# A change to a kernel

A Trainium2 kernel in raw Bass. Each change is traced through the code before it is run; then its result is given, and at the end why.

## The inputs

From the reference program:

~~~python
kernel_name = 'mk_decoder_preln_d1_seqx_r8_6deb45'
~~~

The reference program's inputs, by name, type and shape:

~~~text
x: float32 [4, 256, 256]
itok_BxS_13_99985: int32 [4, 256]
ctx_2048: float32 [4, 256, 256]
L0_attn_conv_w: float32 [3, 256, 192]
L0_attn_conv_b: float32 [192]
L0_attn_wq: float32 [64, 8, 64]
L0_attn_bq: float32 [8, 64]
L0_attn_wk: float32 [64, 8, 64]
L0_attn_bk: float32 [8, 64]
L0_attn_wv: float32 [64, 8, 64]
L0_attn_bv: float32 [8, 64]
L0_attn_wo: float32 [8, 64, 64]
L0_attn_bo: float32 [64]
L0_attn_proj_w: float32 [64, 256]
L0_attn_proj_b: float32 [256]
L0_ffn_W_up: float32 [1024, 256]
L0_ffn_W_gate: float32 [1024, 256]
L0_ffn_W_down: float32 [256, 1024]
~~~

## The kernel

This version passes the check below. Parts that the changes do not touch are left out, as marked.

~~~python
from contextlib import ExitStack
import concourse.bass as bass
from concourse import mybir
ALU = mybir.AluOpType
ACT = mybir.ActivationFunctionType
AX = mybir.AxisListType
F32 = mybir.dt.float32
F16 = mybir.dt.float16
I32 = mybir.dt.int32
U32 = mybir.dt.uint32
ADD_ALL = bass.bass_isa.ReduceOp.add
ABSMAX_ALL = bass.bass_isa.ReduceOp.absmax
P = 128
B, S, D = 4, 256, 256
TAPS = 3
W = 64
H = 8
BLK = 16
E = 4
FE = 1024
PER_EXPERT = 12500 // E
LN_EPS = 1e-5
Q_EPS = 1e-8
NEG = -1e9
EXPONENT = 0x7F800000
HALVES = 2
TILES = 4
NT = 512
NB = NT // BLK
LAG = 3
HID = 4
CHUNKS = 8
NX = HALVES * CHUNKS
MAGIC = 0x5F3759DF
CONV = 6 * TAPS
W1 = W + 1
def plan_banks(uses):
    count, readers, out = {}, {}, {}
    for name, bank, read_by in uses:
        out[name] = (bank, count.get(bank, 0) + 1, readers.get(bank, []))
        count[bank] = count.get(bank, 0) + 1
        readers[bank] = read_by
    return out
def decoder_kernel(nc, x, ids, ctx_w, conv_w, conv_b, wq, bq, wk, bk, wv, bv, wo, bo,
                   proj_w, proj_b, w_up, w_gate, w_down, out):
    stack = ExitStack()
    with stack:
        def sb(name, shape, dt=F32):
            return stack.enter_context(nc.sbuf_tensor(name, shape, dt))
        def sem(name):
            return stack.enter_context(nc.semaphore(name))
# ... lines 52 to 96 left out
        wsum = sb("wsum", [P, 3])
# ... lines 98 to 100 left out
        q_sb = sb("q_sb", [P, B * S])
        k_sb = sb("k_sb", [W, B * S])
        vT_sb = sb("vT_sb", [P, B * S])
        k_hi = sb("k_hi", [W1, B * S], F16)
        k_lo = sb("k_lo", [W1, B * S], F16)
        t_hi_st = sb("t_hi_st", [P, 2 * NB * P], F16)
        t_lo_st = sb("t_lo_st", [P, 2 * NB * P], F16)
        t_hi = t_hi_st[0:W1, :].rearrange("p (b h q) -> p b h q", h=H, q=BLK)
        t_lo = t_lo_st[0:W1, :].rearrange("p (b h q) -> p b h q", h=H, q=BLK)
        s_sb = sb("s_sb", [P, HALVES, NB, BLK])
        smax = sb("smax", [P, HALVES, NB])
# ... lines 112 to 115 left out
        v_bd = sb("v_bd", [P, 8, 4, 2, W])
        hm_hi = [None, None]
        hm_lo = [None, None]
        hm_hi[0] = t_lo_st[:, 0:4096].rearrange("p (e c n) -> p e c n", e=E, c=2)
        hm_lo[0] = t_lo_st[:, 4096:8192].rearrange("p (e c n) -> p e c n", e=E, c=2)
# ... lines 121 to 135 left out
        bank = [stack.enter_context(nc.psum_tensor(f"bank{i}", [P, 512], F32)) for i in range(8)]
        names = ["wmax", "pow_w", "inv_w", "w_scale", "w_back", "bound", "bound1", "pow_b", "inv_b", "one_k", "amax", "pow_a", "inv_a", "t_ab", "t_scale",
                 "f_ab", "f_scale", "cmax", "pow_c", "inv_c", "c_scale", "silu_x", "hid_x", "c2", "y_x",
                 "m0", "m1", "m2", "h0", "h1", "h2", "n0", "n1", "n2", "silu_f", "inv_u", "hid_f",
                 "sg", "y_f", "kb"]
        col = {n: sc[:, i:i + 1] for i, n in enumerate(names)}
# ... lines 142 to 147 left out
        mxs = sem("mxs")
        allm = sem("allm")
        scal = sem("scal")
        xb_ready = sem("xb_ready")
        wT_ready = sem("wT_ready")
        A_ready = sem("A_ready")
        G_ready = sem("G_ready")
        yb_ready = sem("yb_ready")
        dve_ln = sem("dve_ln")
        ln_seed = sem("ln_seed")
        newton = sem("newton")
        ln_done = sem("ln_done")
        xT_ready = sem("xT_ready")
        xlo_ready = sem("xlo_ready")
        wabs_ready = sem("wabs_ready")
        whi_ready = sem("whi_ready")
        wlo_ready = sem("wlo_ready")
        kv_ready = sem("kv_ready")
        q_ready = sem("q_ready")
        khi_ready = sem("khi_ready")
        klo_ready = sem("klo_ready")
        vtok_ready = sem("vtok_ready")
        vbd_ready = sem("vbd_ready")
        thi_ready = sem("thi_ready")
        tlo_ready = sem("tlo_ready")
        sm = sem("sm")
        exp_ready = sem("exp_ready")
        p_ready = sem("p_ready")
        pT_ready = sem("pT_ready")
        u_ready = sem("u_ready")
        y_ready = sem("y_ready")
        x1_ready = sem("x1_ready")
        chi_ready = sem("chi_ready")
        clo_ready = sem("clo_ready")
        mask_ready = sem("mask_ready")
        tlow_ready = sem("tlow_ready")
        tern_ready = sem("tern_ready")
        ffT_ready = sem("ffT_ready")
# ... lines 186 to 194 left out
        stored = sem("stored")
        down_used = sem("down_used")
        down_done = sem("down_done")
        root_steps = sem("root_steps")
        dve_set = sem("dve_set")
        mlo0_ready = sem("mlo0_ready")
        def read_t(h, i):
            return [(thi_ready, H * h + i + 1), (tlo_ready, H * h + i + 1)]
        def ln_uses(which, h, first):
            k = HALVES * (which - 2) + h
            return [((f"tr{which}", h, c), first + c, [(hhi_ready, 2 * k + c + 1), (hlo_ready, 2 * k + c + 1)])
                    for c in range(2)]
        FF = [("up", 0), ("up", 1), ("gate", 0), ("gate", 1), ("down", 0), ("down", 1)]
        uses = [("wqT", 0, [(wT_ready, 1)]), ("wkT", 1, [(wT_ready, 3)])]
        uses += [(("tr1", 0, c), 6 + c, [(xT_ready, c + 1), (xlo_ready, c + 1)]) for c in range(2)]
        uses += [(("kv", 0), 2, [(kv_ready, 2)]), ("A0", 3, [(A_ready, 1)]), ("A1", 4, [(A_ready, 2)])]
        uses += [(("tr1", 1, c), 6 + c, [(xT_ready, c + 3), (xlo_ready, c + 3)]) for c in range(2)]
        uses += [("wvT", 0, [(wT_ready, 6)]), (("q", 0), 1, [(q_ready, 1)]),
                 ("wsum", 6, [(scal, WMEAN)]), ("G", 5, [(G_ready, 2)]),
                 (("v", 0), 0, [(vtok_ready, 1)])]
        uses += [(("t", 0, i), 3 + i % 4, read_t(0, i)) for i in range(H)]
        uses += [(("ctx", e), 1 + e, [(chi_ready, e + 1), (clo_ready, e + 1)]) for e in range(2)]
        uses += [(("kv", 1), 7, [(kv_ready, 4)]), (("q", 1), 0, [(q_ready, 2)]), (("s", 0), 2, [(sm, 1)]),
                 (("v", 1), 1, [(vtok_ready, 2)])]
        uses += [(("t", 1, i), 3 + i % 4, read_t(1, i)) for i in range(H)]
        uses += [("yb", 7, [(yb_ready, 1)]), (("pT", 0), 0, [(pT_ready, 1)])]
        uses += [(("u", 0, i), (2, 0)[i % 2], [(u_ready, i + 1)]) for i in range(TILES)]
        uses += [(("ff", i), 3 + i, [(ffT_ready, i + 1)]) for i in (0, 1)]
        uses += [(("s", 1), 2, [(sm, 6)]), (("y", 0), 7, [(y_ready, 1)])]
        uses += [(("proj", 0, n), n, [(x1_ready, n + 1)]) for n in range(2)]
        uses += [(("ff", i), 3 + i, [(ffT_ready, i + 1)]) for i in (2, 3, 4)]
        uses += [(("ff", 5), 3, [(ffT_ready, 6)])]
        uses += [(("ctx", e), e - 2, [(chi_ready, e + 1), (clo_ready, e + 1)]) for e in (2, 3)]
        uses += [(("pT", 1), 2, [(pT_ready, 2)])]
        uses += [(("u", 1, i), (4, 5, 6, 2)[i], [(u_ready, TILES + i + 1)]) for i in range(TILES)]
        uses += [(("tr2", 0, c), (3, 7)[c], [(hhi_ready, c + 1), (hlo_ready, c + 1)]) for c in range(2)]
        uses += [(("y", 1), 4, [(y_ready, 2)])]
# ... lines 232 to 248 left out
        def filled(eng, name):
            b, n, _ = plan[name]
            eng.wait_ge(written[b], n)
            return bank[b]
        def down_read(eng, k):
            if k % CHUNKS == CHUNKS - 1:
                filled(eng, ("down", k // CHUNKS, 1))
            else:
                eng.wait_ge(down_done, (CHUNKS - 1) * (k // CHUNKS) + k % CHUNKS + 1)
        block = stack.enter_context(nc.Block())
        @block.sync
        def _(sp):
# ... lines 261 to 267 left out
            sp.dma_start(wv_sb[0:W, :], wv.rearrange("d h k -> d (h k)")).then_inc(dma["wv"], 16)
            sp.dma_start(wv_sb[W:W1, :], bv.rearrange("h k -> (h k)").unsqueeze(0)).then_inc(dma["wv"], 16)
            sp.dma_start(convb_sb[:, 0:1], conv_b[W:3 * W].unsqueeze(1)).then_inc(dma["convb"], 16)
            sp.dma_start(convb_sb[0:W, 1:2], conv_b[0:W].unsqueeze(1)).then_inc(dma["convb"], 16)
# ... lines 272 to 305 left out
        def _(pool):
            built = 0
            def const(ins):
                nonlocal built
                built += 1
                ins.then_inc(consts, 1)
                pool.wait_ge(consts, built)
            const(nc.gpsimd.memset(ident[:, :], 0.0))
            const(nc.gpsimd.affine_select(out=ident[:, :], in_=ident[:, :], compare_op=ALU.not_equal, fill=1.0,
                                          base=0, pattern=[[-1, P]], channel_multiplier=1))
            const(nc.gpsimd.memset(key_ok[:, :, :], 1.0))
            const(nc.gpsimd.affine_select(out=key_ok[:, :, :], in_=key_ok[:, :, :], compare_op=ALU.is_ge, fill=0.0,
                                          base=0, pattern=[[-BLK, H], [-1, BLK]], channel_multiplier=1))
            const(nc.gpsimd.affine_select(out=key_ok[:, :, :], in_=key_ok[:, :, :], compare_op=ALU.is_ge, fill=0.0,
                                          base=BLK - 1, pattern=[[BLK, H], [0, BLK]], channel_multiplier=-1))
            const(nc.gpsimd.memset(blkmask[:, :], 1.0))
            const(nc.gpsimd.affine_select(out=blkmask[:, :], in_=blkmask[:, :], compare_op=ALU.is_ge, fill=0.0,
                                          base=0, pattern=[[-BLK, 8]], channel_multiplier=1))
            const(nc.gpsimd.affine_select(out=blkmask[:, :], in_=blkmask[:, :], compare_op=ALU.is_ge, fill=0.0,
                                          base=BLK - 1, pattern=[[BLK, 8]], channel_multiplier=-1))
            const(nc.gpsimd.tensor_copy(ident16[:, :], ident[:, :]))
            pool.wait_ge(wabs_ready, 1)
            nc.gpsimd.partition_all_reduce(allmax[:, 4:5], maxes[:, 4:5], P, ABSMAX_ALL).then_inc(allm, 1)
            pool.wait_ge(allm, 1)
            const(nc.gpsimd.memset(q_sb[W:P, :], 0.0))
            const(nc.gpsimd.memset(q_sb[W:W1, :], 1.0))
            const(nc.gpsimd.memset(G_sb[:, :, :, :], 0.0))
            const(nc.gpsimd.memset(k_lo[W:W1, :], 0.0))
            steps = 0
            def inverse_root(k):
                nonlocal steps
                tiles = slice(TILES * (k % 2), TILES * (k % 2 + 1))
                v, y, a = (root[:, j, tiles] for j in range(3))
                pool.wait_ge(ln_seed, 3 * (k + 1))
                def step(ins):
                    nonlocal steps
                    steps += 1
                    ins.then_inc(newton, 1)
                    if steps % NEWTON:
                        pool.wait_ge(newton, steps)
                for n in range(3):
                    step(nc.gpsimd.tensor_tensor(a, y, y, ALU.mult))
                    step(nc.gpsimd.tensor_tensor(a, a, v, ALU.mult))
                    step(nc.gpsimd.tensor_scalar(a, a, -0.5, 1.5, ALU.mult, ALU.add))
                    step(nc.gpsimd.tensor_tensor(y if n < 2 else rstd[:, tiles], y, a, ALU.mult))
            inverse_root(1)
            pool.wait_ge(mxs, 2)
            nc.gpsimd.partition_all_reduce(allmax[:, 0:2], maxes[:, 0:2], P, ABSMAX_ALL).then_inc(allm, 1)
            pool.wait_ge(mxs, 3)
            nc.gpsimd.partition_all_reduce(allmax[:, 3:4], maxes[:, 3:4], P, ABSMAX_ALL).then_inc(allm, 1)
            def spread_v(h):
                m = blkmask[:, :].rearrange("p (b c) -> p c b", b=2).unsqueeze(3).to_broadcast([P, 4, 2, W])
                pool.wait_ge(vtok_ready, h + 1)
                for i in range(TILES):
                    for b in range(2):
                        v = v_tok[:, h, i, :].unsqueeze(1).to_broadcast([P, 4, W])
                        nc.gpsimd.tensor_tensor(v_bd[:, TILES * h + i, :, b, :], v, m[:, :, b, :],
                                                ALU.mult).then_inc(vbd_ready, 1)
            def negative(i):
                w_nat = (up_nat, gate_nat, down_nat)[i]
                pool.wait_ge(scal, TERN)
                nc.gpsimd.tensor_scalar(tern[:, i, :], w_nat[:, :, :].rearrange("p a b -> p (a b)"),
                                        col[f"n{i}"], None, ALU.is_lt).then_inc(tlow_ready, 1)
            negative(0)
            pool.wait_ge(mxs, 4)
            nc.gpsimd.partition_all_reduce(allmax[:, 2:3], maxes[:, 2:3], P, ABSMAX_ALL).then_inc(allm, 1)
            negative(1)
            pool.wait_ge(ln_done, 8)
            spread_v(0)
            negative(2)
            pool.wait_ge(dma["projb"], 16)
            pool.wait_ge(dma["x"], 16 * 8)
            for h in range(HALVES):
                tiles = slice(TILES * h, TILES * (h + 1))
                nc.gpsimd.tensor_tensor(x_sb[:, tiles, :], x_sb[:, tiles, :],
                                        projb_sb[:, :].unsqueeze(1).to_broadcast([P, TILES, D]),
                                        ALU.add).then_inc(xb_ready, 1)
            spread_v(1)
            def mask_low(h):
                half = slice(NT * h, NT * (h + 1))
                pool.wait_ge(hlo_ready, 2 * h + 2)
                for e in range(1, E):
                    for c in range(2):
                        nc.gpsimd.tensor_tensor(hm_lo[h][:, e, c, :], hT_lo[:, c, half], mask[:, e, half],
                                                ALU.mult).then_inc(mlo_ready, 1)
            pool.wait_ge(mask_ready, 6)
            mask_low(0)
            inverse_root(3)
            pool.wait_ge(tern_ready, 2)
            mask_low(1)
            inverse_root(4)
            inverse_root(5)
        @block.scalar
        def _(act):
            for name, dst, wsrc, bsrc in (("wq", wq_sb, wq, bq), ("wk", wk_sb, wk, bk)):
                act.dma_start(dst[0:W, :], wsrc.rearrange("d h k -> d (h k)")).then_inc(dma[name], 16)
                act.dma_start(dst[W:W1, :], bsrc.rearrange("h k -> (h k)").unsqueeze(0)).then_inc(dma[name], 16)
                if name == "wq":
                    act.wait_ge(dve_set, 1)
# ... lines 405 to 408 left out
            def features(h):
                for c in range(2):
                    src = filled(act, ("tr1", h, c))[:, :].rearrange("p (n s) -> p n s", n=2)
                    nc.scalar.activation(xT_hi[:, c, 2 * h:2 * h + 2, 2:], src, ACT.Copy,
                                         scale=2048.0).then_inc(xT_ready, 1)
            def abs_sum(i):
                name, w_nat = (("up", up_nat), ("gate", gate_nat), ("down", down_nat))[i]
                act.wait_ge(dma[name], 16)
                nc.scalar.activation(tern[:, i, :], w_nat[:, :, :].rearrange("p a b -> p (a b)"), ACT.Abs,
                                     accum_out=wsum[:, i:i + 1]).then_inc(acc_w, 1)
            def keys_values(h):
                half = slice(NT * h, NT * (h + 1))
                src = filled(act, ("kv", h))
                nc.scalar.activation(k_sb[:, half], src[0:W, :], ACT.Identity,
                                     bias=convb_sb[0:W, 0:1], scale=col["w_back"][0:W]).then_inc(kv_ready, 1)
                nc.scalar.activation(vT_sb[W:P, half], src[W:P, :], ACT.Identity,
                                     bias=convb_sb[W:P, 0:1], scale=col["w_back"][W:P]).then_inc(kv_ready, 1)
            def key_high(h):
                half = slice(NT * h, NT * (h + 1))
                act.wait_ge(kv_ready, 2 * h + 1)
                nc.scalar.activation(k_hi[0:W, half], k_sb[:, half], ACT.Copy,
                                     scale=col["one_k"][0:W]).then_inc(khi_ready, 1)
            def queries(h):
                src = filled(act, ("q", h))
                nc.scalar.activation(q_sb[0:W, NT * h:NT * (h + 1)], src[0:W, :], ACT.Identity,
                                     bias=convb_sb[0:W, 1:2], scale=col["w_back"][0:W]).then_inc(q_ready, 1)
            def value_tokens(h):
                src = filled(act, ("v", h))
                nc.scalar.activation(v_tok[:, h, :, :], src[:, 0:TILES * W].rearrange("p (i w) -> p i w", w=W),
                                     ACT.Copy).then_inc(vtok_ready, 1)
            def t_high(h, heads):
                for i in heads:
                    src = filled(act, ("t", h, i))[0:W1, :].rearrange("p (b q) -> p b q", q=BLK)
                    nc.scalar.activation(t_hi[:, NB * h:NB * (h + 1), i, :], src, ACT.Copy,
                                         scale=col["t_scale"][0:W1]).then_inc(thi_ready, 1)
            def softmax_exp(h):
                act.wait_ge(sm, 5 * h + 3)
                nc.scalar.activation(s_sb[:, h], s_sb[:, h], ACT.Exp).then_inc(exp_ready, 1)
            def transposed_p(h):
                src = filled(act, ("pT", h))
                nc.scalar.activation(pT_sb[:, h], src[:, :].rearrange("p (i m) -> p i m", m=P),
                                     ACT.Copy).then_inc(pT_ready, 1)
            def mixed_values(h, i):
                if h and i == 0:
                    filled(act, ("y", h - 1))
                src = filled(act, ("u", h, i))[:, :].rearrange("p (c h q) -> p h c q", c=4, h=H)
                nc.scalar.activation(u_sb[:, :, 64 * i:64 * i + 64].rearrange("p h (c q) -> p h c q", c=4),
                                     src, ACT.Copy).then_inc(u_ready, 1)
            def heads_out(h):
                src = filled(act, ("y", h))
                nc.scalar.activation(y_sb[:, h], src[:, 0:NT // 2], ACT.Identity, bias=ybias[:, :]).then_inc(y_ready, 1)
            def ctx_high(e):
                src = filled(act, ("ctx", e))[:, :].rearrange("p (c r) -> p c r", c=2)
                nc.scalar.activation(ctxT_hi[:, :, e, :], src, ACT.Copy, scale=col["c_scale"]).then_inc(chi_ready, 1)
            def ff_evac(i):
                name, j = FF[i]
                src = filled(act, ("ff", i))[:, :].bitcast(F16)
                dst = {"up": upT, "gate": gateT}.get(name)
                dst = dst[:, j, :] if dst is not None else downT[:, 4 * j:4 * j + 4, :]
                if name == "down":
                    src = src.rearrange("p (c d) -> p c d", d=D)
                nc.scalar.activation(dst, src, ACT.Copy).then_inc(ffT_ready, 1)
            act.wait_ge(scal, W_SCALE)
            nc.scalar.activation(convw_hi[:, :, :, :], convw_sb[:, :, :, :], ACT.Copy,
                                 scale=col["w_scale"]).then_inc(whi_ready, 1)
            features(0)
            abs_sum(0)
            src = filled(act, "wqT")[:, 0:4 * W1].rearrange("p (i w) -> p i w", w=W1)
            nc.scalar.activation(wqT[:, :, :], src, ACT.Copy).then_inc(wT_ready, 1)
            act.wait_ge(dve_set, 7)
            src = filled(act, "wkT")[:, 0:4 * W1].rearrange("p (i w) -> p i w", w=W1)
            for s in range(2):
                rows = slice(W * s, W * s + W)
                nc.scalar.activation(wkT[rows, :, s, :], src[rows], ACT.Copy).then_inc(wT_ready, 1)
            abs_sum(1)
            act.wait_ge(dma["convb"], 32)
            act.wait_ge(scal, W_BACK)
            keys_values(0)
            for j in range(2):
                src = filled(act, f"A{j}")[0:W1, 0:4 * W1].rearrange("p (i w) -> p i w", w=W1)
                nc.scalar.activation(A_sb[0:W1, 4 * j:4 * j + 4, :], src, ACT.Copy).then_inc(A_ready, 1)
            src = filled(act, "wvT")[:, 0:4 * W1].rearrange("p (i w) -> p i w", w=W1)
            for s in range(2):
                nc.scalar.activation(wvT[:, :, s, :], src[:, :, 0:W], ACT.Copy).then_inc(wT_ready, 1)
            nc.scalar.activation(bvT[:, :], src[:, :, W], ACT.Copy).then_inc(wT_ready, 1)
            queries(0)
            features(1)
            abs_sum(2)
            act.wait_ge(consts, CONSTS)
            src = filled(act, "G")[:, :].rearrange("p (h w) -> p h w", w=W)
            for s in range(2):
                rows = slice(W * s, W * s + W)
                nc.scalar.activation(G_sb[rows, :, s, :], src[rows], ACT.Copy).then_inc(G_ready, 1)
            value_tokens(0)
            act.wait_ge(scal, T_SCALE)
            nc.scalar.activation(k_hi[W:W1, :], q_sb[W:W1, :], ACT.Copy, scale=col["one_k"][W:W1]).then_inc(khi_ready, 1)
            key_high(0)
            t_high(0, range(0, 4))
            act.wait_ge(scal, C_SCALE)
            for e in range(4):
                t_high(0, (4 + e,))
                if e < 2:
                    ctx_high(e)
                if e == 2:
                    keys_values(1)
            key_high(1)
            queries(1)
            value_tokens(1)
            t_high(1, range(0, 3))
            softmax_exp(0)
            for i in range(3, H):
                t_high(1, (i,))
                if i == 6:
                    transposed_p(0)
            for i in range(TILES):
                mixed_values(0, i)
# ... lines 525 to 537 left out
            def ln_high(which, h):
                if which == 3:
                    act.wait_ge(mhi_ready, E * (h + 1))
                for c in range(2):
                    src = filled(act, (f"tr{which}", h, c))
                    nc.scalar.activation(hT_hi[:, c, NT * h:NT * (h + 1)], src[:, :], ACT.Copy,
                                         scale=2048.0).then_inc(hhi_ready, 1)
            def hid_high(k):
                act.wait_ge(hid_ready, k + 1)
                if k >= HID:
                    down_read(act, k - HID)
                nc.scalar.activation(hid_hi[:, k % HID, :], hid[:, k % HID, :], ACT.Copy).then_inc(hidhi_ready, 1)
            ln_high(2, 0)
            nc.scalar.activation(table[:, 1:2], ones[:, 0:1], ACT.Silu)
            heads_out(1)
            for k in range(2 * NX):
                if k == NX:
                    act.wait_ge(scal, TERN)
                src = filled(act, ("up", k))
                if k >= 2:
                    act.wait_ge(hid_ready, k - 1)
                nc.scalar.activation(silu_sb[:, k % 2, :], src[:, :], ACT.Silu,
                                     scale=col["silu_x" if k < NX else "silu_f"]).then_inc(silu_ready, 1)
                if k:
                    hid_high(k - 1)
# ... lines 563 to 573 left out
        def _(dve):
# ... lines 575 to 581 left out
            def stats_of(k, x_of):
                for i in range(TILES):
                    T = TILES * (k % 2) + i
                    nc.vector.bn_stats(stats[:, T, :], x_of[:, T, :]).then_inc(dve_ln, 1)
            def moments(k):
                tiles = slice(TILES * (k % 2), TILES * (k % 2 + 1))
                for i in range(TILES):
                    T = TILES * (k % 2) + i
# ... lines 590 to 602 left out
            def inverse_root(k):
                nonlocal roots
                tiles = slice(0, TILES)
                v, z, a = (root[:, j, tiles] for j in range(3))
                def step(ins):
                    nonlocal roots
                    roots += 1
                    ins.then_inc(root_steps, 1)
                    dve.wait_ge(root_steps, roots)
# ... lines 612 to 626 left out
            def normalise(k, x_of):
                if k in POOL_ROOTS:
                    dve.wait_ge(newton, NEWTON * (POOL_ROOTS.index(k) + 1))
                else:
                    inverse_root(k)
                if k >= 2:
                    for c in range(2):
                        filled(dve, (f"tr{k // 2}", k % 2, c))
                for i in range(TILES):
                    T = TILES * (k % 2) + i
                    nc.vector.tensor_scalar(ln_sb[:, T, :], x_of[:, T, :], mv[:, T, 0:1], rstd[:, T:T + 1],
                                            ALU.subtract, ALU.mult).then_inc(ln_done, 1)
            step = 0
            def scalar(*steps):
                nonlocal step
                for ins in steps:
                    ins.then_inc(scal, 1)
                    step += 1
                dve.wait_ge(scal, step)
            ts = nc.vector.tensor_scalar
            def w_step(i):
                nonlocal step
                if i == 0:
                    dve.wait_ge(allm, 1)
                    ins = ts(col["wmax"], allmax[:, 4:5], 1e-30, None, ALU.max)
                else:
                    dve.wait_ge(scal, i)
                if i == 1:
                    ins = nc.vector.tensor_single_scalar(col["pow_w"].bitcast(U32), col["wmax"].bitcast(U32),
# ... lines 656 to 658 left out
                elif i == 3:
                    ins = ts(col["w_scale"], col["inv_w"], 2.0 ** 14, None, ALU.mult)
                ins.then_inc(scal, 1)
                step += 1
            def features_low(h):
                for c in range(2):
                    src = filled(dve, ("tr1", h, c))[:, :].rearrange("p (n s) -> p n s", n=2)
                    dve.wait_ge(xT_ready, 2 * h + c + 1)
                    nc.vector.scalar_tensor_tensor(xT_lo[:, c, 2 * h:2 * h + 2, 2:], src, 2048.0,
                                                   xT_hi[:, c, 2 * h:2 * h + 2, 2:], ALU.mult,
                                                   ALU.subtract).then_inc(xlo_ready, 1)
# ... lines 670 to 672 left out
            normalise(0, x_nat)
            assert step == W_SCALE
            dve.wait_ge(dma["n1"], 16)
            stats_of(1, x_nat)
            dve.wait_ge(whi_ready, 1)
            nc.vector.scalar_tensor_tensor(convw_lo[:, :, :, :], convw_sb[:, :, :, :], col["w_scale"],
                                           convw_hi[:, :, :, :], ALU.mult, ALU.subtract).then_inc(wlo_ready, 1)
            features_low(0)
            moments(1)
            scalar(ts(col["w_back"], col["pow_w"], 2.0 ** -25, None, ALU.mult))
            assert step == W_BACK
            nc.vector.tensor_reduce(maxes[:, 0:1], convw_sb[:, :, :, :].rearrange("p a b c -> p (a b c)"), AX.X,
                                    ALU.max, apply_absolute_value=True).then_inc(mxs, 1)
            dve.wait_ge(dma["convb"], 32)
            nc.vector.tensor_reduce(maxes[:, 1:2], convb_sb[:, :], AX.X, ALU.max,
                                    apply_absolute_value=True).then_inc(mxs, 1)
            normalise(1, x_nat)
            dve.wait_ge(A_ready, 2)
            nc.vector.tensor_reduce(maxes[:, 3:4], A_sb[:, :, :].rearrange("p h w -> p (h w)"), AX.X, ALU.max,
                                    apply_absolute_value=True).then_inc(mxs, 1)
            dve.wait_ge(allm, 2)
            bound = float(TAPS * D)
            scalar(nc.vector.scalar_tensor_tensor(col["bound"], allmax[:, 0:1], bound, allmax[:, 1:2],
                                                  ALU.mult, ALU.add))
            scalar(nc.vector.tensor_scalar_add(col["bound1"], col["bound"], 1.0))
            scalar(nc.vector.tensor_single_scalar(col["pow_b"].bitcast(U32), col["bound1"].bitcast(U32), EXPONENT,
                                                  ALU.bitwise_and))
            scalar(nc.vector.reciprocal(col["inv_b"], col["pow_b"]))
            scalar(ts(col["one_k"], col["inv_b"], 2.0 ** 14, None, ALU.mult))
            dve.wait_ge(allm, 3)
            scalar(ts(col["amax"], allmax[:, 3:4], 1e-30, None, ALU.max))
            scalar(nc.vector.tensor_single_scalar(col["pow_a"].bitcast(U32), col["amax"].bitcast(U32), EXPONENT,
                                                  ALU.bitwise_and))
            scalar(nc.vector.reciprocal(col["inv_a"], col["pow_a"]))
            scalar(ts(col["t_scale"], col["inv_a"], col["inv_b"], 2.0 ** 6, ALU.mult, ALU.mult))
            assert step == T_SCALE
            features_low(1)
            scalar(ts(col["f_ab"], col["pow_a"], col["pow_b"], 2.0 ** -23, ALU.mult, ALU.mult))
            scalar(ts(col["f_scale"], col["f_ab"], col["pow_b"], None, ALU.mult))
            scalar(nc.vector.tensor_reduce(causal[:, :], key_ok[:, :, :].rearrange("p h k -> p k h"), AX.X, ALU.add))
            scalar(ts(causal[:, :], causal[:, :], 1.0, -NEG, ALU.subtract, ALU.mult))
            src = filled(dve, "wsum")
            scalar(*(ts(col[f"m{i}"], src[:, i:i + 1], 1.0 / (FE * D), Q_EPS, ALU.mult, ALU.add) for i in range(3)))
            assert step == WMEAN
            scalar(*(ts(col[f"n{i}"], col[f"m{i}"], -0.5, None, ALU.mult) for i in range(3)))
            scalar(*(ts(col[f"h{i}"], col[f"m{i}"], 0.5, None, ALU.mult) for i in range(3)))
            assert step == TERN
            scalar(ts(col["silu_f"], col["m0"], 2.0 ** -11, None, ALU.mult),
                   nc.vector.reciprocal(col["inv_u"], col["m0"]),
                   ts(col["sg"], col["m0"], col["m1"], 2.0, ALU.mult, ALU.mult))
            scalar(ts(col["hid_f"], col["inv_u"], 2.0 ** -12, None, ALU.mult),
                   ts(col["y_f"], col["sg"], col["m2"], None, ALU.mult))
            def key_low(h):
                half = slice(NT * h, NT * (h + 1))
                dve.wait_ge(khi_ready, h + 2)
                nc.vector.scalar_tensor_tensor(k_lo[0:W, half], k_sb[:, half], col["one_k"][0:W], k_hi[0:W, half],
                                               ALU.mult, ALU.subtract).then_inc(klo_ready, 1)
            def t_low(h, heads):
                for i in heads:
                    src = filled(dve, ("t", h, i))[0:W1, :].rearrange("p (b q) -> p b q", q=BLK)
                    dve.wait_ge(thi_ready, H * h + i + 1)
                    nc.vector.scalar_tensor_tensor(t_lo[:, NB * h:NB * (h + 1), i, :], src, col["t_scale"][0:W1],
                                                   t_hi[:, NB * h:NB * (h + 1), i, :], ALU.mult,
                                                   ALU.subtract).then_inc(tlo_ready, 1)
            def softmax_in(h):
                src = filled(dve, ("s", h))[:, :].rearrange("p (b k) -> p b k", k=BLK)
                nc.vector.scalar_tensor_tensor(s_sb[:, h], src, col["f_scale"],
                                               causal[:, :].unsqueeze(1).to_broadcast([P, NB, BLK]),
                                               ALU.mult, ALU.add).then_inc(sm, 1)
                dve.wait_ge(sm, 5 * h + 1)
                nc.vector.tensor_reduce(smax[:, h], s_sb[:, h], AX.X, ALU.max).then_inc(sm, 1)
                dve.wait_ge(sm, 5 * h + 2)
                nc.vector.tensor_tensor(s_sb[:, h], s_sb[:, h], smax[:, h].unsqueeze(2).to_broadcast([P, NB, BLK]),
                                        ALU.subtract).then_inc(sm, 1)
            def softmax_out(h):
                dve.wait_ge(exp_ready, h + 1)
                nc.vector.tensor_reduce(ssum[:, h], s_sb[:, h], AX.X, ALU.add).then_inc(sm, 1)
                dve.wait_ge(sm, 5 * h + 4)
                nc.vector.reciprocal(rsum[:, h], ssum[:, h]).then_inc(sm, 1)
                dve.wait_ge(sm, 5 * h + 5)
                nc.vector.tensor_tensor(s_sb[:, h], s_sb[:, h], rsum[:, h].unsqueeze(2).to_broadcast([P, NB, BLK]),
                                        ALU.mult).then_inc(p_ready, 1)
            def ctx_low(e):
                dve.wait_ge(chi_ready, e + 1)
                src = filled(dve, ("ctx", e))[:, :].rearrange("p (c r) -> p c r", c=2)
                nc.vector.scalar_tensor_tensor(ctxT_lo[:, :, e, :], src, col["c_scale"], ctxT_hi[:, :, e, :],
                                               ALU.mult, ALU.subtract).then_inc(clo_ready, 1)
            def ternary(i):
                w_nat = (up_nat, gate_nat, down_nat)[i]
                dve.wait_ge(tlow_ready, i + 1)
                nc.vector.scalar_tensor_tensor(tern[:, i, :], w_nat[:, :, :].rearrange("p a b -> p (a b)"),
                                               col[f"h{i}"], tern[:, i, :], ALU.is_gt,
                                               ALU.subtract).then_inc(tern_ready, 1)
# ... lines 766 to 770 left out
            t_low(0, range(2, 4))
            dve.wait_ge(allm, 4)
            scalar(ts(col["cmax"], allmax[:, 2:3], 1e-12, None, ALU.max))
            scalar(nc.vector.tensor_single_scalar(col["pow_c"].bitcast(U32), col["cmax"].bitcast(U32), EXPONENT,
                                                  ALU.bitwise_and))
            scalar(nc.vector.reciprocal(col["inv_c"], col["pow_c"]))
            scalar(ts(col["c_scale"], col["inv_c"], 2.0 ** 14, None, ALU.mult))
            assert step == C_SCALE
            scalar(ts(col["silu_x"], col["pow_c"], 2.0 ** -25, None, ALU.mult))
            scalar(ts(col["hid_x"], col["inv_c"], 2.0 ** -28, None, ALU.mult))
            scalar(ts(col["c2"], col["pow_c"], col["pow_c"], 2.0 ** -11, ALU.mult, ALU.mult))
            scalar(ts(col["y_x"], col["c2"], col["pow_c"], None, ALU.mult))
            assert step == SCALARS
            t_low(0, range(4, 5))
            for e in range(2):
# ... lines 786 to 802 left out
            for e in range(1, E):
                ts(mask[:, e, :], ids_sb[:, :], float(e * PER_EXPERT), None, ALU.is_ge).then_inc(mask_ready, 1)
            dve.wait_ge(mask_ready, 1)
            ts(mask[:, 0, :], mask[:, 1, :], -1.0, 1.0, ALU.mult, ALU.add).then_inc(mask_ready, 1)
# ... lines 807 to 811 left out
            def add_attention(h):
                for n in range(2):
                    src = filled(dve, ("proj", h, n))[:, :].rearrange("p (b d) -> p b d", b=2)
                    tiles = slice(TILES * h + 2 * n, TILES * h + 2 * n + 2)
                    nc.vector.tensor_tensor(x_sb[:, tiles, :], src, x_sb[:, tiles, :], ALU.add).then_inc(x1_ready, 1)
                dve.wait_ge(x1_ready, 2 * h + 2)
# ... lines 818 to 825 left out
            def ln_low(which, h):
                if which == 3:
                    dve.wait_ge(mlo_ready, MLO * (h + 1))
                k = HALVES * (which - 2) + h
                for c in range(2):
                    src = filled(dve, (f"tr{which}", h, c))
                    dve.wait_ge(hhi_ready, 2 * k + c + 1)
                    nc.vector.scalar_tensor_tensor(hT_lo[:, c, NT * h:NT * (h + 1)], src[:, :], 2048.0,
                                                   hT_hi[:, c, NT * h:NT * (h + 1)], ALU.mult,
                                                   ALU.subtract).then_inc(hlo_ready, 1)
            def masked(dst, src, h, e):
                half = slice(NT * h, NT * (h + 1))
                return nc.vector.tensor_tensor(dst[h][:, e, :, :], src[:, :, half],
                                               mask[:, e, half].unsqueeze(1).to_broadcast([P, 2, NT]), ALU.mult)
            def mask_high(h, e):
                dve.wait_ge(hhi_ready, 2 * h + 2)
                masked(hm_hi, hT_hi, h, e).then_inc(mhi_ready, 1)
            def mask_low(h):
                dve.wait_ge(hlo_ready, 2 * h + 2)
                masked(hm_lo, hT_lo, h, 0).then_inc(mlo0_ready, 1)
            def hid_low(k):
                dve.wait_ge(hidhi_ready, k + 1)
                nc.vector.tensor_tensor(hid_lo[:, k % HID, :], hid[:, k % HID, :], hid_hi[:, k % HID, :],
                                        ALU.subtract).then_inc(hidlo_ready, 1)
            def add_down(n):
                for i in range(TILES):
                    src = filled(dve, ("down", n, i // 2))[:, D * (i % 2):D * (i % 2) + D]
                    T = TILES * (n % 2) + i
                    nc.vector.scalar_tensor_tensor(x_sb[:, T, :], src, col["y_x" if n < 2 else "y_f"],
                                                   x_sb[:, T, :], ALU.mult, ALU.add).then_inc(down_used, 1)
# ... lines 856 to 902 left out
        def _(pe):
            def begin(name):
                b, _, readers = plan[name]
                for s, v in readers:
                    pe.wait_ge(s, v)
                return bank[b]
            def end(name, ins):
                ins.then_inc(written[plan[name][0]], 1)
            mm = nc.tensor.matmul
            pe.wait_ge(consts, 2)
            def weight_transposes(name, w_sb):
                o = begin(name + "T")
                pe.wait_ge(dma[name], 32)
                for i in range(4):
                    last = nc.tensor.transpose(o[:, W1 * i:W1 * i + W1], w_sb[:, P * i:P * i + P], ident[0:W1, 0:W1])
                end(name + "T", last)
            def transposes(which, h):
                o = [begin((f"tr{which}", h, c)) for c in range(2)]
                for i in range(TILES):
                    pe.wait_ge(ln_done, 8 * (which - 1) + TILES * h + i + 1)
                    for c in range(2):
                        last = nc.tensor.transpose(o[c][:, P * i:P * i + P],
                                                   ln_sb[:, TILES * h + i, P * c:P * c + P], ident[:, :])
                        if i == TILES - 1:
                            end((f"tr{which}", h, c), last)
            def score_weights():
                pe.wait_ge(wT_ready, 3)
                for j in range(2):
                    o = begin(f"A{j}")
                    for i in range(2):
                        last = mm(o[0:W1, 2 * W1 * i:2 * W1 * (i + 1)], wqT[:, 2 * j + i, :],
                                  wkT[:, 2 * j + i, :, :].rearrange("p s w -> p (s w)"), start=True, stop=True)
                    end(f"A{j}", last)
            def value_weights():
                pe.wait_ge(wT_ready, 6)
                o = begin("G")
                pe.wait_ge(dma["wo"], 32)
                for i in range(4):
                    last = mm(o[:, P * i:P * i + P], wvT[:, i, :, :].rearrange("p s w -> p (s w)"),
                              wo_sb[:, i, :, :].rearrange("p s w -> p (s w)"), start=True, stop=True)
                end("G", last)
            def head_bias():
                o = begin("yb")
                for s in range(2):
                    for i in range(4):
                        for g in range(2):
                            last = mm(o[W * s:W * s + W, 0:1], wo_sb[:, i, g, :], bvT[:, i:i + 1],
                                      start=(i == 0 and g == 0), stop=(i == 3 and g == 1))
                end("yb", last)
            def conv(name, h, part=range(CONV)):
                if part[0] == 0:
                    begin((name, h))
                o = bank[plan[(name, h)][0]]
                cols = slice(W, 3 * W) if name == "kv" else slice(0, W)
                m = P if name == "kv" else W
                for i in part:
                    product, c, tap = i // (2 * TAPS), i // TAPS % 2, i % TAPS
                    w, xs = ((convw_hi, xT_hi), (convw_lo, xT_hi), (convw_hi, xT_lo))[product]
                    if i == 0:
                        pe.wait_ge(whi_ready, 1)
                    if product == 1:
                        pe.wait_ge(wlo_ready, 1)
                    if tap == 0 and product != 1:
                        pe.wait_ge(xlo_ready if product else xT_ready, 2 * h + c + 1)
                    last = mm(o[0:m, :].rearrange("p (n s) -> p n s", n=2), w[:, tap, c, cols],
                              xs[:, c, 2 * h:2 * h + 2, tap:tap + S],
                              start=(i == 0), stop=(i == CONV - 1))
                if part[-1] == CONV - 1:
                    end((name, h), last)
            def value_tokens(h):
                o = begin(("v", h))
                pe.wait_ge(kv_ready, 2 * h + 2)
                for i in range(TILES):
                    last = nc.tensor.transpose(o[:, W * i:W * i + W],
                                               vT_sb[W:P, NT * h + P * i:NT * h + P * (i + 1)], ident[W:P, W:P])
                end(("v", h), last)
            def t_product(h, i):
                if i == 0:
                    pe.wait_ge(consts, CONSTS)
                    pe.wait_ge(A_ready, 2)
                    pe.wait_ge(q_ready, h + 1)
                o = begin(("t", h, i))
                end(("t", h, i), mm(o[0:W1, :], A_sb[:, i, :], q_sb[:, NT * h:NT * (h + 1)], start=True, stop=True))
            def scores(h, blocks):
                o = bank[plan[("s", h)][0]]
                if blocks[0] == 0:
                    begin(("s", h))
                    pe.wait_ge(klo_ready, h + 1)
                    pe.wait_ge(tlo_ready, H * (h + 1))
                for j in blocks:
                    g = NB * h + j
                    cols = slice(BLK * g, BLK * (g + 1))
                    th = t_hi[:, g, :, :].rearrange("p h q -> p (h q)")
                    tl = t_lo[:, g, :, :].rearrange("p h q -> p (h q)")
                    d = o[:, BLK * j:BLK * (j + 1)]
                    mm(d, th, k_hi[:, cols], start=True, stop=False)
                    mm(d, th, k_lo[:, cols], start=False, stop=False)
                    last = mm(d, tl, k_hi[:, cols], start=False, stop=True)
                if blocks[-1] == NB - 1:
                    end(("s", h), last)
            def transposed_p(h):
                o = begin(("pT", h))
                pe.wait_ge(p_ready, h + 1)
                for i in range(TILES):
                    last = nc.tensor.transpose(o[:, P * i:P * i + P],
                                               s_sb[:, h, 8 * i:8 * i + 8, :].rearrange("p b k -> p (b k)"), ident[:, :])
                end(("pT", h), last)
            def mixed_values(h, i):
                pe.wait_ge(pT_ready, h + 1)
                o = begin(("u", h, i))
                pe.wait_ge(vbd_ready, 2 * (TILES * h + i + 1))
                for c in range(4):
                    last = mm(o[:, P * c:P * c + P],
                              v_bd[:, TILES * h + i, c, :, :].rearrange("p b w -> p (b w)"),
                              pT_sb[:, h, i, :], start=True, stop=True)
                end(("u", h, i), last)
            def heads_out(h):
                pe.wait_ge(G_ready, 2)
                o = begin(("y", h))
                pe.wait_ge(u_ready, TILES * (h + 1))
                for i in range(H):
                    last = mm(o[:, 0:NT // 2], G_sb[:, i, :, :].rearrange("p b w -> p (b w)"), u_sb[:, i, :],
                              start=(i == 0), stop=(i == H - 1))
                end(("y", h), last)
            def project(h):
                pe.wait_ge(y_ready, h + 1)
                pe.wait_ge(dma["proj"], 32)
                for n in range(2):
                    o = begin(("proj", h, n))
                    end(("proj", h, n), mm(o[:, :], y_sb[:, h, P * n:P * n + P],
                                           proj_sb[:, :, :].rearrange("p b d -> p (b d)"), start=True, stop=True))
# ... lines 1034 to 1048 left out
            def ctx_transposes(e):
                o = begin(("ctx", e))
                pe.wait_ge(dma["ctx"], 16)
                for c in range(2):
                    for r in range(2):
                        last = nc.tensor.transpose(o[:, D * c + P * r:D * c + P * r + P],
                                                   ctx_nat[:, e, r, P * c:P * c + P], ident[:, :])
                end(("ctx", e), last)
            def warm_up(n):
                for i in range(n):
                    mm(bank[5][:, 0:P], ones[:, :], ones[:, :], start=True, stop=True)
            pe.wait_ge(dve_set, 6)
            warm_up(WARM[0])
            weight_transposes("wq", wq_sb)
            weight_transposes("wk", wk_sb)
            warm_up(WARM[1])
            transposes(1, 0)
            warm_up(WARM[2])
            conv("kv", 0)
            score_weights()
            weight_transposes("wv", wv_sb)
            conv("q", 0)
            transposes(1, 1)
            value_weights()
            value_tokens(0)
            o = begin("wsum")
            pe.wait_ge(acc_w, 3)
            end("wsum", mm(o[:, 0:3], ones[:, :], wsum[:, :], start=True, stop=True))
            for i in range(H):
                t_product(0, i)
                if i < 6:
                    conv("kv", 1, range(3 * i, 3 * i + 3))
                if i in (4, 5):
                    ctx_transposes(i - 4)
            conv("q", 1)
            scores(0, range(0, 8))
            value_tokens(1)
            t_product(1, 0)
            scores(0, range(8, 16))
            for i in range(1, H):
                t_product(1, i)
                if i < 3:
                    scores(0, range(8 * i + 8, 8 * i + 16))
                if i == 5:
                    head_bias()
                if i == 6:
                    transposed_p(0)
            for i in range(TILES):
                mixed_values(0, i)
# ... lines 1098 to 1169 left out
                if k < 2 * NX:
                    up(k)
                if k == 0:
                    project(1)
                if k >= LAG:
                    down(k - LAG)
                if k == TR2:
                    transposes(2, 1)
                if k in (TR3, TR3 + CHUNKS):
                    transposes(3, (k - TR3) // CHUNKS)
TR2 = 5
TR3 = 14
WARM = (12, 5, 3)
POOL_ROOTS = (1, 3, 4, 5)
NEWTON = 12
MLO = 6
W_SCALE = 4
W_BACK = 5
T_SCALE = 14
WMEAN = 21
TERN = 27
C_SCALE = 36
SCALARS = 40
CONSTS = 13
_INS = [("x", "x"), ("ids", "itok_BxS_13_99985"), ("ctx", "ctx_2048"), ("conv_w", "L0_attn_conv_w"),
        ("conv_b", "L0_attn_conv_b"), ("wq", "L0_attn_wq"), ("bq", "L0_attn_bq"), ("wk", "L0_attn_wk"),
        ("bk", "L0_attn_bk"), ("wv", "L0_attn_wv"), ("bv", "L0_attn_bv"), ("wo", "L0_attn_wo"),
        ("bo", "L0_attn_bo"), ("proj_w", "L0_attn_proj_w"), ("proj_b", "L0_attn_proj_b"),
        ("w_up", "L0_ffn_W_up"), ("w_gate", "L0_ffn_W_gate"), ("w_down", "L0_ffn_W_down")]
def kernel(**inputs):
    import numpy as _np
    import concourse.bacc as _bacc
    from concourse import mybir as _mybir
    from concourse.bass_utils import run_bass_kernel_spmd as _run
    nc = _bacc.Bacc("TRN2", target_bir_lowering=False, num_devices=1)
    arrays, args = {}, []
    for short, name in _INS:
        a = _np.ascontiguousarray(inputs[name])
        arrays[f"in_{short}_dram"] = a
        args.append(nc.dram_tensor(f"in_{short}_dram", a.shape, _mybir.dt.from_np(a.dtype), kind="ExternalInput").ap())
    result = nc.dram_tensor("out_dram", (B, S, D), F32, kind="ExternalOutput").ap()
# ... lines 1211 to 1214 left out
~~~

## The check

Each version is built for the chip and then run in the instruction-level simulator with its race detector on. The run must end, and the outputs must be finite and agree with the reference within bounds. A version can fail by a data race, a semaphore race, a deadlock, NaN or inf, wrong values, a read of memory that it has not written, or a refusal by the build. The simulator fills memory that was never written with NaN and refuses most reads of bytes that still belong to an earlier tile.

## Change 1, to the kernel above

~~~diff
--- before.py
+++ after.py
@@ -164,6 +164,7 @@
         wlo_ready = sem("wlo_ready")
         kv_ready = sem("kv_ready")
         q_ready = sem("q_ready")
+        row_ready = sem("row_ready")
         khi_ready = sem("khi_ready")
         klo_ready = sem("klo_ready")
         vtok_ready = sem("vtok_ready")
@@ -210,7 +211,7 @@
         uses += [(("kv", 0), 2, [(kv_ready, 2)]), ("A0", 3, [(A_ready, 1)]), ("A1", 4, [(A_ready, 2)])]
         uses += [(("tr1", 1, c), 6 + c, [(xT_ready, c + 3), (xlo_ready, c + 3)]) for c in range(2)]
         uses += [("wvT", 0, [(wT_ready, 6)]), (("q", 0), 1, [(q_ready, 1)]),
-                 ("wsum", 6, [(scal, WMEAN)]), ("G", 5, [(G_ready, 2)]),
+                 ("wsum", 2, [(scal, WMEAN)]), ("G", 1, [(G_ready, 2)]),
                  (("v", 0), 0, [(vtok_ready, 1)])]
         uses += [(("t", 0, i), 3 + i % 4, read_t(0, i)) for i in range(H)]
         uses += [(("ctx", e), 1 + e, [(chi_ready, e + 1), (clo_ready, e + 1)]) for e in range(2)]
@@ -366,6 +367,8 @@
                 pool.wait_ge(scal, TERN)
                 nc.gpsimd.tensor_scalar(tern[:, i, :], w_nat[:, :, :].rearrange("p a b -> p (a b)"),
                                         col[f"n{i}"], None, ALU.is_lt).then_inc(tlow_ready, 1)
+            pool.wait_ge(scal, ONE_K)
+            nc.gpsimd.tensor_scalar(k_hi[W:W1, :], q_sb[W:W1, :], col["one_k"][W:W1], None, ALU.mult).then_inc(row_ready, 1)
             negative(0)
             pool.wait_ge(mxs, 4)
             nc.gpsimd.partition_all_reduce(allmax[:, 2:3], maxes[:, 2:3], P, ABSMAX_ALL).then_inc(allm, 1)
@@ -491,19 +494,20 @@
             for s in range(2):
                 nc.scalar.activation(wvT[:, :, s, :], src[:, :, 0:W], ACT.Copy).then_inc(wT_ready, 1)
             nc.scalar.activation(bvT[:, :], src[:, :, W], ACT.Copy).then_inc(wT_ready, 1)
+            abs_sum(2)
             queries(0)
             features(1)
-            abs_sum(2)
             act.wait_ge(consts, CONSTS)
+            value_tokens(0)
+            act.wait_ge(scal, ONE_K)
+            key_high(0)
+            act.wait_ge(scal, T_SCALE)
+            t_high(0, range(0, 2))
             src = filled(act, "G")[:, :].rearrange("p (h w) -> p h w", w=W)
             for s in range(2):
                 rows = slice(W * s, W * s + W)
                 nc.scalar.activation(G_sb[rows, :, s, :], src[rows], ACT.Copy).then_inc(G_ready, 1)
-            value_tokens(0)
-            act.wait_ge(scal, T_SCALE)
-            nc.scalar.activation(k_hi[W:W1, :], q_sb[W:W1, :], ACT.Copy, scale=col["one_k"][W:W1]).then_inc(khi_ready, 1)
-            key_high(0)
-            t_high(0, range(0, 4))
+            t_high(0, range(2, 4))
             act.wait_ge(scal, C_SCALE)
             for e in range(4):
                 t_high(0, (4 + e,))
@@ -699,6 +703,7 @@
                                                   ALU.bitwise_and))
             scalar(nc.vector.reciprocal(col["inv_b"], col["pow_b"]))
             scalar(ts(col["one_k"], col["inv_b"], 2.0 ** 14, None, ALU.mult))
+            assert step == ONE_K
             dve.wait_ge(allm, 3)
             scalar(ts(col["amax"], allmax[:, 3:4], 1e-30, None, ALU.max))
             scalar(nc.vector.tensor_single_scalar(col["pow_a"].bitcast(U32), col["amax"].bitcast(U32), EXPONENT,
@@ -706,11 +711,11 @@
             scalar(nc.vector.reciprocal(col["inv_a"], col["pow_a"]))
             scalar(ts(col["t_scale"], col["inv_a"], col["inv_b"], 2.0 ** 6, ALU.mult, ALU.mult))
             assert step == T_SCALE
-            features_low(1)
             scalar(ts(col["f_ab"], col["pow_a"], col["pow_b"], 2.0 ** -23, ALU.mult, ALU.mult))
             scalar(ts(col["f_scale"], col["f_ab"], col["pow_b"], None, ALU.mult))
             scalar(nc.vector.tensor_reduce(causal[:, :], key_ok[:, :, :].rearrange("p h k -> p k h"), AX.X, ALU.add))
             scalar(ts(causal[:, :], causal[:, :], 1.0, -NEG, ALU.subtract, ALU.mult))
+            features_low(1)
             src = filled(dve, "wsum")
             scalar(*(ts(col[f"m{i}"], src[:, i:i + 1], 1.0 / (FE * D), Q_EPS, ALU.mult, ALU.add) for i in range(3)))
             assert step == WMEAN
@@ -724,7 +729,7 @@
                    ts(col["y_f"], col["sg"], col["m2"], None, ALU.mult))
             def key_low(h):
                 half = slice(NT * h, NT * (h + 1))
-                dve.wait_ge(khi_ready, h + 2)
+                dve.wait_ge(khi_ready, h + 1)
                 nc.vector.scalar_tensor_tensor(k_lo[0:W, half], k_sb[:, half], col["one_k"][0:W], k_hi[0:W, half],
                                                ALU.mult, ALU.subtract).then_inc(klo_ready, 1)
             def t_low(h, heads):
@@ -987,6 +992,7 @@
                 o = bank[plan[("s", h)][0]]
                 if blocks[0] == 0:
                     begin(("s", h))
+                    pe.wait_ge(row_ready, 1)
                     pe.wait_ge(klo_ready, h + 1)
                     pe.wait_ge(tlo_ready, H * (h + 1))
                 for j in blocks:
@@ -1069,13 +1075,14 @@
             weight_transposes("wv", wv_sb)
             conv("q", 0)
             transposes(1, 1)
-            value_weights()
             value_tokens(0)
             o = begin("wsum")
             pe.wait_ge(acc_w, 3)
             end("wsum", mm(o[:, 0:3], ones[:, :], wsum[:, :], start=True, stop=True))
             for i in range(H):
                 t_product(0, i)
+                if i == 1:
+                    value_weights()
                 if i < 6:
                     conv("kv", 1, range(3 * i, 3 * i + 3))
                 if i in (4, 5):
@@ -1185,6 +1192,7 @@
 MLO = 6
 W_SCALE = 4
 W_BACK = 5
+ONE_K = 10
 T_SCALE = 14
 WMEAN = 21
 TERN = 27
~~~

### Trace

1. The hunks, in order.
- New semaphore `row_ready`.
- Bank plan: `"wsum"` moves from bank 6 to 2, `"G"` from bank 5 to 1.
- Pool: `pool.wait_ge(scal, ONE_K)`, then a `tensor_scalar` writing `k_hi[W:W1, :]` from `q_sb[W:W1, :]` and `col["one_k"]`, raising `row_ready`.
- ScalarE: `abs_sum(2)` moves before `queries(0)`. `value_tokens(0)`, `key_high(0)` and `t_high(0, range(0, 2))` move before the G evacuation. The row write to `k_hi` and its `khi_ready` increment go.
- VectorE: `assert step == ONE_K`.
- VectorE: `features_low(1)` moves four `scalar` steps later.
- `key_low` waits `khi_ready >= h + 1`.
- `scores` gains `pe.wait_ge(row_ready, 1)`.
- TensorE: `value_weights()` moves behind `t_product(0, 1)`.
- `ONE_K = 10`.

2. The constant. `W_BACK = 5`, then `bound` 6, `bound1` 7, `pow_b` 8, `inv_b` 9, `one_k` 10. The assert holds. `amax`, `pow_a`, `inv_a`, `t_scale` give 14 = `T_SCALE`. `features_low` raises no `scal`, so `f_ab`, `f_scale`, two `causal` steps and three `m` steps still end at 21 = `WMEAN`.

3. The plan, listed per bank in `uses` order with `plan_banks` counts.
- Bank 1: `wkT` n=1; `("q",0)` n=2; `G` n=3, waits `q_ready >= 1`; `("ctx",0)` n=4, waits `G_ready >= 2`; `("v",1)` n=5.
- Bank 2: `("kv",0)` n=1; `wsum` n=2, waits `kv_ready >= 2`; `("ctx",1)` n=3, waits `scal >= 21`; `("s",0)` n=4.
- Bank 5: `("t",0,2)` is now n=1 with no readers.
- Bank 6: `("tr1",0,0)`, `("tr1",1,0)`, then `("t",0,3)` n=3, waits `xT_ready >= 3` and `xlo_ready >= 3`.

Does TensorE issue in that order? Bank 1: `conv("q", 0)`, `value_weights()` at i=1, `ctx_transposes(0)` at i=4, `value_tokens(1)`. Bank 2: `conv("kv", 0)`, `wsum`, `ctx_transposes(1)` at i=5, `scores(0, ...)`. Both match the counts. Bank 5 earlier holds only `warm_up` output, which nothing reads. Both writers are matmuls, and the Trainium skill, page "PSUM — Partial Sum Buffer", states that matmuls start and complete in program order; `t_product` has `start=True`.

4. Can the reordered queues close a cycle? TensorE's new order: `value_tokens(0)`, `wsum`, t0, `conv("kv",1)` 0..2, t1, G, conv 3..5, t2, conv 6..8, t3, conv 9..11, t4, conv 12..14, ctx0, t5, conv 15..17, ctx1.
- `wsum` needs `acc_w >= 3`. `abs_sum(2)` follows the `wvT` copies and needs only `dma["down"]`.
- t0 needs `q_ready >= 1` and `A_ready >= 2`, both raised by ScalarE before `features(1)`.
- `begin(("kv",1))` on bank 7 needs `xT_ready >= 4` and `xlo_ready >= 4`. `features_low(1)` needs `("tr1",1,c)` filled and `xT_ready` 3 and 4. The four steps now ahead of it wait only on `scal`. VectorE reaches them after `allm >= 3`, which Pool raises before its new `scal >= 10` wait, and `one_k` itself needs only `allm >= 2`.
- G needs `wT_ready >= 6`, `q_ready >= 1` and `dma["wo"]`, all earlier.
- ScalarE's `t_high(0, range(0, 2))` needs t0, t1 and `scal >= 14`; its G copy needs G, issued after t1.
- ctx0 needs `G_ready >= 2`, raised before `t_high(0, range(2, 4))`.
- t4 needs `thi_ready >= 1` and `tlo_ready >= 1`.
- ctx1 needs `scal >= 21`, which follows `filled(dve, "wsum")`.

Every printed wait is met by an instruction that does not depend on the waiter. Lines 766 to 770, between `ternary` and `t_low(0, range(2, 4))`, are left out.

5. `khi_ready`. Its printed increments are now `key_high(0)` (1) and `key_high(1)` (2), both on ScalarE's FIFO queue, so `h + 1` names the right half. `key_high(0)` reads `col["one_k"]`, written at step 10, under `act.wait_ge(scal, ONE_K)`, and `k_sb` under `kv_ready >= 1`. Steps up to 10 are each followed by `dve.wait_ge(scal, step)`, so the value 10 has one source.

6. The new Pool instruction. Operands: `k_hi[64:65, 0:1024]` fp16, `q_sb[64:65, :]` fp32 and a pointer scalar on partition 64, all in SBUF, so the PSUM ban does not apply. The Trainium skill does not say whether this cast is refused on GpSimd. The printed Pool code already writes fp16 (`ident16`), uses a pointer scalar in `negative`, and addresses partition 64 alone in `memset(k_lo[W:W1, :])`. Row 64 of `q_sb` is written by `const(memset(q_sb[W:W1, :], 1.0))`, followed by `pool.wait_ge(consts, built)`, which orders the read. Concurrent ScalarE writes go to `q_sb[0:W]` and `k_hi[0:W]`, different partitions. The reader `scores` waits `row_ready >= 1`, which has one increment, and the row covers both halves. The neighbour before is `partition_all_reduce` into `allmax[:, 3:4]`; the one after is `negative(0)` behind `scal >= 27`. Neither shares bytes with it. The value is 1.0 times a power of two, the same product as before.

7. Waits lost with the removed ScalarE row write. `act.wait_ge(scal, T_SCALE)` remains before `t_high`. `act.wait_ge(consts, CONSTS)` remains before the G copy. Counting `const` calls: `ident` 2, `key_ok` 3, `blkmask` 3, `ident16` 1, making 9; then `q_sb` 10 and 11, `G_sb` 12, `k_lo` 13 = `CONSTS`. The zeroing of `G_sb` therefore precedes its copy, and `scores` is behind `consts >= 13` through `t_product`.

8. The `causal` reduce reads `key_ok`, written by Pool (consts 3 to 5), and now runs before `features_low(1)`. Is it still ordered? VectorE passed `dve.wait_ge(allm, 1)`, and Pool's first all-reduce is issued after its waits on `consts` up to 9. That chain closes it.

9. Bank collisions from new concurrency. The same PSUM page warns that two engines on one bank and quadrant collide, reads included.
- Bank 2: ScalarE's two reads of `("kv",0)` finish (`kv_ready >= 2`) before the `wsum` matmul. VectorE's three reads raise `scal` 19 to 21 before ctx1.
- Bank 1: `queries(0)` finishes before G; both G copies finish before ctx0.
- Banks 6 and 7: VectorE reads each after `xT_ready` marks ScalarE's read done. t3 now waits `xlo_ready >= 3` directly.
- Bank 0: `("v",0)` waits `wT_ready >= 6`, which `value_weights` used to supply first; `begin(("v", 0))` carries the same wait as reader of `wvT`.

No pair overlaps.

10. `tern` reuse. `abs_sum(i)` writes `tern[:, i, :]` as scratch, and `negative(i)` overwrites it after `scal >= 27`. The chain `acc_w >= 3`, `wsum` matmul, `filled(dve, "wsum")`, `scal` 27 is intact. `wvT` and `wo_sb` are read later by G than before; no printed line rewrites them, and `head_bias` reads `wo_sb` later still. Their declarations are left out.

11. Weighing. The counts agree, the plan order matches issue order on banks 1, 2, 5 and 6, and no cycle or unordered access appears in the printed lines. The riskiest new access is TensorE's read of `k_hi` row 64, now written by GpSimd, closed by `pe.wait_ge(row_ready, 1)`; second is ctx1 overwriting bank 2, closed by `(scal, WMEAN)`. The remaining doubts, in order, are a build refusal of the Pool instruction and the omitted VectorE lines. The version is expected to pass.

Verdict before the run: it passes the check (chance of passing: 80 in 100).

### Result

The version failed with a data race.

~~~text
RaceCondition: Serialization hazard (Pool instruction with Q7 core 4 reading SBUF partitions 64-79 then Pool instruction with Q7 core 0 reading SBUF partitions 64-79): the earlier instruction is Pool instruction #36 and engine Pool is only synchronized with Pool instructions through #35 when the current instruction issues; two Q7 cores both reading, or both writing, the same 16 SBUF partitions at the same time can corrupt data and hang the Pool engine (seen on trn2 hardware). Make the Pool engine wait for the earlier instruction's completion before it issues the current one.
Earlier instruction:
I-159 :  PL PartitionAllReduce wait:S[mxs]>=3 out=[dt.float32@allmax_set+3:[[5, 128], [1, 1]]] in=[dt.float32@maxes_set+3:[[5, 128], [1, 1]]] isa_opcode=240 verify=True op_name=PartitionAllReduce _channels=128 _reduce_op=ReduceOp.absmax  update:S[allm]++1
Current instruction:
I-161 :  PL TensorScalarPtr wait:S[scal]>=10 out=[dt.float16@k_hi_set+65536:[[1024, 1], [1, 1024]]] in=[dt.float32@q_sb_set+65536:[[1024, 1], [1, 1024]], dt.float32@sc_set+3081:[[48, 1], [1, 1]]] op0=AluOpType.mult reverse0=False op1=AluOpType.bypass reverse1=False apply_transpose=False is_tensor_scalar_addr=False is_scalar_tensor_tensor=False is_tensor_tensor_scan=False negate_second_output=False  update:S[row_ready]++1
~~~

## Trying a fix

The message pairs the absmax `partition_all_reduce` of `maxes[:, 3:4]` (#36, raising `allm` to 3) with the new `tensor_scalar`. Q7 cores are counted from the operand's start partition, so the one-partition row `q_sb[W:W1, :]` runs on core 0, while core 4 reads partitions 64-79 for the 128-channel reduce. The added `pool.wait_ge(scal, ONE_K)` rests only on `allm >= 2`; synchronization stops at #35. A repair can wait for `allm >= 3`. The same slip follows: `negative(0)` reads all 128 partitions, core 4 again on 64-79, and its `scal >= TERN` wait does not imply that the row instruction ended. It needs `row_ready >= 1`. Waits on both sides of the row instruction keep the move to Pool.

~~~diff
--- before.py
+++ after.py
@@ -368,6 +368,8 @@
                 nc.gpsimd.tensor_scalar(tern[:, i, :], w_nat[:, :, :].rearrange("p a b -> p (a b)"),
                                         col[f"n{i}"], None, ALU.is_lt).then_inc(tlow_ready, 1)
+            pool.wait_ge(allm, 3)
             pool.wait_ge(scal, ONE_K)
             nc.gpsimd.tensor_scalar(k_hi[W:W1, :], q_sb[W:W1, :], col["one_k"][W:W1], None, ALU.mult).then_inc(row_ready, 1)
+            pool.wait_ge(row_ready, 1)
             negative(0)
             pool.wait_ge(mxs, 4)
~~~

Both neighbours of the row instruction are now ordered by completion. `allm` reaches 3 through three earlier Pool all-reduces, the fourth being issued later, and `row_ready` has one increment, so neither wait can close a cycle or miscount. The bank moves and reordered queues keep matching counts. The remaining risk is a fault that this early stop hid, mostly around the left-out lines; it weighs little. Chance of passing: 88 in 100.

The patched version passed the check.

The run confirms that the patched version passes the check; it was not run on a chip. The patch cures the fault. The wait on `allm` suffices for the reported pair; the wait on `row_ready` covers `negative(0)`. No run left it out alone, so its need rests on the rule in the message and not on a run. Pool gives up overlap of the row instruction with the all-reduce before it and with `negative(0)` after it. No part of the change is lost.

## Why change 1 failed

The Trainium skill, page "GPSIMD Engine Reference", says that consecutive Pool instructions are no barrier between cores; the message adds that two cores on the same 16 partitions can corrupt data and hang the engine, as seen on trn2. Whether they meet depends on timing. Before the change, the all-reduce's successor was `negative(0)`, whose wait for `TERN` lies behind VectorE's `dve.wait_ge(allm, 3)`.

The trace in hindsight. Step 6 found both neighbours and dismissed them with "Neither shares bytes with it." It assumed that shared bytes are the only hazard between consecutive Pool instructions, and did not ask which all-reduce `scal >= 10` proves complete. Step 4 held the answer: "`one_k` itself needs only `allm >= 2`". The printed code also showed the pattern: `pool.wait_ge(allm, 1)` stands between the first all-reduce and `memset(q_sb[W:P, :], 0.0)`, which also starts at partition 64 and shares no bytes with it. Step 6 cited `memset(k_lo[W:W1, :])` as precedent without noting that the previous `const` wait precedes it.

Step 4's "which Pool raises before its new `scal >= 10` wait" is false as an order: the all-reduce is issued before that wait, but its increment can come later. The absence of a cycle is unaffected. Step 5's "Steps up to 10 are each followed by `dve.wait_ge(scal, step)`" overstates the code: `w_step` has no trailing wait, only `dve.wait_ge(scal, i)` at the start of its next step, and no printed wait for step 4 comes directly after it. Its conclusion about the value 10 still holds. The counts in steps 2 and 7 and the bank lists in step 3 recount correctly.

Step 11's "no cycle or unordered access appears in the printed lines" is false for the unordered part: both Pool instructions are printed. The trace named no fault at all.

To carry over. When a GpSimd compute instruction is inserted, count its Q7 cores from the start partition of each operand. Wherever it and an earlier or later GpSimd instruction would have different cores both reading, or both writing, the same 16 partitions, the later of the two must issue only once the earlier is proven complete, even with no bytes shared. For a wait on another engine's counter, work out which GpSimd increment that exact value implies.
